# Causal linear attention followed by a chunked Mamba scan

A Trainium2 kernel in Tile, and a series of changes to it. Each change is traced through the code, then its result is given.

The kernel runs causal linear attention with a residual per sample into the DRAM tiles `x1`, then four Mamba blocks per sample, which two `Stream` objects work through in jobs of 384 columns and eight slots each. The traces take `L` = 2304, so `NC` is 6. `slot(k)` is the main loop: GpSimd weighs and VectorE scans the `u` tiles, ScalarE makes the decays, TensorE gathers into PSUM, and DMAs go out on the sync queue. Attention, job preparation and the hand-over `pass_on` are Python generators whose stages `beside` slips into each slot's two halves, `"a"` and `"b"`. The counter `banks` keeps at most three `ps1` tiles open in code order. Tile derives all semaphores from tile accesses, and a tile that reuses a slot waits for the slot's earlier tile to be released.

## The inputs

The reference program's inputs, by name, type and shape:

~~~text
x: float32 [8, 512, 48, 48]
L0_conv_Wq: float32 [512, 512]
L0_conv_bq: float32 [512]
L0_conv_Wkv: float32 [1024, 512]
L0_conv_bkv: float32 [1024]
L1_conv_in_proj_w: float32 [4, 512, 128]
L1_conv_conv_w: float32 [4, 256, 4]
L1_conv_conv_b: float32 [4, 256]
L1_conv_x_proj_w: float32 [4, 40, 256]
L1_conv_dt_proj_w: float32 [4, 256, 8]
L1_conv_dt_proj_b: float32 [4, 256]
L1_conv_A_log: float32 [4, 256, 16]
L1_conv_D: float32 [4, 256]
L1_conv_out_proj_w: float32 [4, 128, 256]
~~~

## The kernel

This version passes the check below.

~~~python
from contextlib import ExitStack
import numpy as np
import concourse.bass as bass
import concourse.tile as tile
from concourse import mybir
from concourse._compat import with_exitstack
F32 = mybir.dt.float32
AF = mybir.ActivationFunctionType
ALU = mybir.AluOpType
AX = mybir.AxisListType
PSUM = bass.MemoryType.PSUM
DRAM = bass.MemoryType.DRAM
P = 128
T = 128
LC = 384
NG = 2
SLOTS = 8
BANKS = 3
LEAD = 8
AHEAD = 20
C_ID, C_MASK, C_GRP, C_ALL, C_TRI, C_SEL, C_BC = 0, 128, 256, 384, 512, 640, 672
C_REP = C_BC + 512
C_SUM = C_REP + 256
C_END = C_SUM + 64
def constants():
    c = np.zeros((P, C_END), np.float32)
    p = np.arange(P)
    c[:, C_ID : C_ID + P] = p[:, None] == p[None, :]
    c[:, C_MASK : C_MASK + P] = p[:, None] <= p[None, :]
    c[:, C_GRP : C_GRP + P] = np.where(p[:, None] // 16 == p[None, :] // 16, 1.0 / 16.0, 0.0)
    same = p[:, None] % 64 == p[None, :] % 64
    c[:, C_ALL : C_ALL + P] = same
    c[:, C_TRI : C_TRI + P] = same & (p[:, None] // 64 <= p[None, :] // 64)
    for t in range(4):
        for half in range(2):
            head = 2 * t + half
            c[half * 64 : half * 64 + 64, C_SEL + t * 8 + head] = 1.0
            c[head, C_BC + t * P + half * 64 : C_BC + t * P + half * 64 + 64] = 1.0
    for g in range(2):
        c[:, C_REP + g * P : C_REP + (g + 1) * P] = p[:, None] == 64 * g + p[None, :] % 64
    c[:, C_SUM : C_SUM + 64] = p[:, None] % 64 == p[None, :64]
    return c
@with_exitstack
def attention_then_mamba_kernel(
    ctx: ExitStack,
    tc: tile.TileContext,
    x: bass.AP,
    consts: bass.AP,
    wqkv: bass.AP,
    bqk: bass.AP,
    bv: bass.AP,
    win: bass.AP,
    wconv: bass.AP,
    bconv: bass.AP,
    wxp: bass.AP,
    wdt: bass.AP,
    bdt: bass.AP,
    alog: bass.AP,
    dskip: bass.AP,
    wout: bass.AP,
    out: bass.AP,
):
    nc = tc.nc
    B, _, L = x.shape
    NS = 16
    NC = L // LC
    assert L % LC == 0 and LC % T == 0
    cpool = ctx.enter_context(tc.tile_pool(name="consts", bufs=1))
    wpool = ctx.enter_context(tc.tile_pool(name="weights", bufs=1))
    apool = ctx.enter_context(tc.tile_pool(name="attention", bufs=1))
    mpool = ctx.enter_context(tc.tile_pool(name="mamba", bufs=2))
    small = ctx.enter_context(tc.tile_pool(name="small", bufs=2))
    dpool = ctx.enter_context(tc.tile_pool(name="scratch", bufs=4, space=DRAM))
    ps1 = ctx.enter_context(tc.tile_pool(name="ps1", bufs=BANKS, space=PSUM))
    psa = ctx.enter_context(tc.tile_pool(name="psa", bufs=2, space=PSUM))
    psx = ctx.enter_context(tc.tile_pool(name="psx", bufs=1, space=PSUM))
    psy = ctx.enter_context(tc.tile_pool(name="psy", bufs=1, space=PSUM))
    cst = cpool.tile([P, C_END], F32, name="cst")
    nc.sync.dma_start(out=cst, in_=consts)
    ident = cst[:, C_ID : C_ID + P]
    mask = cst[:, C_MASK : C_MASK + P]
    grp = cst[:, C_GRP : C_GRP + P]
    k_all = cst[:, C_ALL : C_ALL + P]
    k_tri = cst[:, C_TRI : C_TRI + P]
    hsel = cst[:, C_SEL : C_SEL + 32].rearrange("p (t m) -> p t m", t=4)
    hbc = cst[0:8, C_BC : C_BC + 512].rearrange("p (t m) -> p t m", t=4)
    rep = cst[:, C_REP : C_REP + 256].rearrange("p (g m) -> p g m", g=2)
    pair_sum = cst[:, C_SUM : C_SUM + 64]
    wq_sb = cpool.tile([P, 4, 1536], F32, name="wq_sb")
    for kt in range(4):
        nc.sync.dma_start(out=wq_sb[:, kt, :], in_=wqkv[kt * P : (kt + 1) * P, :])
    bqk_sb = cpool.tile([P, 8], F32, name="bqk_sb")
    nc.sync.dma_start(out=bqk_sb, in_=bqk)
    bv_sb = cpool.tile([P, 512], F32, name="bv_sb")
    nc.sync.dma_start(out=bv_sb, in_=bv.to_broadcast([P, 512]))
    power = cpool.tile([P, 4], F32, name="power")
    nc.gpsimd.memset(power, -0.5)
    banks = [0]
    def bank(name):
        banks[0] += 1
        assert banks[0] <= BANKS, name
        return ps1.tile([P, 512], F32, tag="bank", name=name)
    def free(n=1):
        banks[0] -= n
    def group_norm(stats, name, bufs, result):
        yield "a", 1, 0
        mv = small.tile([P, 4, 2], F32, tag="mv", name=f"mv_{name}", bufs=1)
        for ct in range(4):
            nc.vector.bn_aggr(mv[:, ct, :], stats[:, ct].rearrange("p c s -> p (c s)"))
        mean_ps = bank(f"gm_{name}")
        nc.tensor.matmul(mean_ps[:, 0:4], grp, mv[:, :, 0], start=True, stop=True)
        yield "a", 1, 0
        gm = small.tile([P, 3, 4], F32, tag="gm", name=f"gm_{name}", bufs=1)
        nc.vector.tensor_copy(gm[:, 0, :], mean_ps[:, 0:4])
        free()
        nc.vector.tensor_sub(gm[:, 1, :], mv[:, :, 0], gm[:, 0, :])
        nc.vector.tensor_mul(gm[:, 2, :], gm[:, 1, :], gm[:, 1, :])
        nc.vector.tensor_add(gm[:, 2, :], gm[:, 2, :], mv[:, :, 1])
        var_ps = bank(f"gv_{name}")
        nc.tensor.matmul(var_ps[:, 0:4], grp, gm[:, 2, :], start=True, stop=True)
        yield "a", 0, 0
        nc.vector.tensor_scalar_add(gm[:, 2, :], var_ps[:, 0:4], 1e-5)
        free()
        norm = small.tile([P, 3, 4], F32, tag=f"norm{name[0]}", name=f"norm_{name}", bufs=bufs)
        nc.gpsimd.tensor_tensor(norm[:, 0, :], gm[:, 2, :], power, ALU.pow)
        yield "a", 0, 0
        nc.vector.scalar_tensor_tensor(
            norm[:, 1, :], gm[:, 0, :], -1.0, norm[:, 0, :], ALU.mult, ALU.mult
        )
        nc.vector.scalar_tensor_tensor(
            norm[:, 2, :], gm[:, 1, :], float(L), norm[:, 0, :], ALU.mult, ALU.mult
        )
        result.append(norm)
    done = {}
    def attention(b):
        xv = x[b].rearrange("(t p) l -> p t l", p=P)
        x1 = dpool.tile([512, L], F32, tag="x1", name=f"x1_{b}", bufs=B)
        x1v = x1.rearrange("(t p) l -> p t l", p=P)
        stats = small.tile([P, 4, L // T, 6], F32, tag="stats", name=f"stats_a{b}", bufs=1)
        def load(c, what):
            xa = apool.tile([P, 4, LC], F32, tag="xa", name=f"{what}_{b}_{c}", bufs=2)
            nc.sync.dma_start(out=xa, in_=xv[:, :, c * LC : (c + 1) * LC])
            return xa
        nxt = load(0, "xs")
        for c in range(NC):
            yield "a", 0, 0
            xa, nxt = nxt, (load(c + 1, "xs") if c + 1 < NC else load(0, "xn"))
            for ct in range(4):
                nc.vector.bn_stats(stats[:, ct, c, :], xa[:, ct, :])
        result = []
        yield from group_norm(stats[:, :, 0:NC], f"a{b}", 1, result)
        norm = result.pop()
        stats = small.tile([P, 4, L // T, 6], F32, tag="stats", name=f"stats_m{b}", bufs=1)
        S = apool.tile([P, 4, P], F32, tag="S", name=f"S_{b}")
        nc.gpsimd.memset(S, 0.0)
        def finish(xr, ops, ds, i):
            nc.vector.tensor_add(xr, xr, ops)
            free()
            if ds is not None:
                for par in range(2):
                    h = slice(par * 64, par * 64 + 64)
                    nc.vector.tensor_add(S[h, :, h], S[h, :, h], ds[h, :, h])
                free()
            for ct in range(4):
                nc.vector.bn_stats(stats[:, ct, i, :], xr[:, ct, :])
            nc.sync.dma_start(out=x1v[:, :, i * T : (i + 1) * T], in_=xr)
        last = None
        for c in range(NC):
            n = f"{b}_{c}"
            yield "a", 0, 0
            xn = nxt
            if last is not None:
                finish(*last)
                last = None
            for ct in range(4):
                nc.gpsimd.tensor_scalar(
                    xn[:, ct, :],
                    xn[:, ct, :],
                    norm[:, 0, ct : ct + 1],
                    norm[:, 1, ct : ct + 1],
                    ALU.mult,
                    ALU.add,
                )
            fs = [apool.tile([P, 4, LC], F32, tag=f"f{j}", name=f"f{j}_{n}") for j in range(2)]
            qT, kT = fs
            before = None
            for j in range(2):
                for o in range(4):
                    if before:
                        yield "a", 0, 0
                        nc.vector.scalar_tensor_tensor(*before)
                        free()
                    yield "a+", 1, 8
                    ps = bank(f"qk{j}_{o}_{n}")[:, 0:LC]
                    for kt in range(4):
                        nc.tensor.matmul(
                            ps,
                            wq_sb[:, kt, j * 512 + o * P : j * 512 + (o + 1) * P],
                            xn[:, kt, :],
                            start=(kt == 0),
                            stop=(kt == 3),
                        )
                    yield "b", 0, 0
                    bias = bqk_sb[:, j * 4 + o : j * 4 + o + 1]
                    ex = apool.tile([P, 512], F32, tag="ex", name=f"ex{j}_{o}_{n}", bufs=4)[:, 0:LC]
                    nc.scalar.activation(ex, ps, AF.Exp, bias=bias)
                    nc.scalar.activation(ps, ps, AF.Relu, bias=bias)
                    before = (fs[j][:, o, :], ex, 1.0, ps, ALU.min, ALU.add)
            pr = []
            def heads(os):
                kcs = []
                for o in os:
                    kc = bank(f"kc{o}_{n}")[:, 0:LC]
                    for u in range(o + 1):
                        nc.tensor.matmul(
                            kc,
                            k_tri if u == o else k_all,
                            kT[:, u, :],
                            start=(u == 0),
                            stop=(u == o),
                        )
                    kcs.append((o, kc))
                return kcs
            def products(kcs):
                for o, kc in kcs:
                    p_ = apool.tile([P, 512], F32, tag="ex", name=f"pr{o}_{n}", bufs=4)[:, 0:LC]
                    nc.vector.tensor_mul(p_, qT[:, o, :], kc)
                    free()
                    pr.append(p_)
            yield "a", 0, 0
            nc.vector.scalar_tensor_tensor(*before)
            free()
            yield "a+", 2, 6
            kcs = heads([0, 1])
            yield "a", 0, 0
            products(kcs)
            yield "a+", 1, 6
            kcs = heads([2])
            yield "a", 0, 0
            products(kcs)
            yield "a+", 1, 8
            kcs = heads([3])
            yield "a", 0, 0
            products(kcs)
            yield "a+", 1, 8
            den = bank(f"den_{n}")
            for o in range(4):
                nc.tensor.matmul(
                    den[0:8, 0:LC], hsel[:, o, :], pr[o], start=(o == 0), stop=(o == 3)
                )
            yield "a", 0, 0
            rd = small.tile([8, LC], F32, tag="rd", name=f"rd_{n}", bufs=1)
            nc.vector.tensor_scalar_add(rd, den[0:8, 0:LC], 1e-10)
            free()
            nc.vector.reciprocal(rd, rd)
            rbs = []
            for o in range(4):
                if o == 0:
                    yield "b", 2, 4
                elif o == 2:
                    yield "a", 0, 0
                    for v_, rb in rbs:
                        nc.vector.tensor_mul(v_, v_, rb)
                        free()
                    rbs = []
                    yield "a+", 2, 4
                rb = bank(f"rb{o}_{n}")[:, 0:LC]
                nc.tensor.matmul(rb, hbc[:, o, :], rd, start=True, stop=True)
                rbs.append((qT[:, o, :], rb))
            for i in range(c * (LC // T), (c + 1) * (LC // T)):
                n = f"{b}_{i}"
                cols = slice(i * T, (i + 1) * T)
                sub = slice(i * T - c * LC, (i + 1) * T - c * LC)
                yield "a", 0, 0
                for v_, rb in rbs:
                    nc.vector.tensor_mul(v_, v_, rb)
                    free()
                rbs = []
                if last is not None:
                    finish(*last)
                    last = None
                yield "a+", 1, 8
                xr = apool.tile([P, 4, T], F32, tag="xr", name=f"xr_{n}")
                nc.sync.dma_start(out=xr, in_=xv[:, :, cols])
                vps = bank(f"v_{n}")
                for kt in range(4):
                    nc.tensor.matmul(
                        vps,
                        xn[:, kt, sub],
                        wq_sb[:, kt, 1024:1536],
                        start=(kt == 0),
                        stop=(kt == 3),
                    )
                more = i + 1 < L // T
                yield "a", 0, 0
                v = apool.tile([P, 512], F32, tag="v", name=f"vs_{n}")
                nc.vector.tensor_add(v, vps, bv_sb)
                free()
                yield "a+", 2 + more, 6
                scs = [bank(f"sc{par}_{n}").rearrange("p (o t) -> p o t", o=4) for par in range(2)]
                for o in range(4):
                    for par in range(2):
                        rows = slice(par * 64, par * 64 + 64)
                        nc.tensor.matmul(
                            scs[par][:, o, :], kT[rows, o, sub], qT[rows, o, sub], start=True, stop=True
                        )
                if more:
                    klp = bank(f"klp_{n}").rearrange("p (o t) -> p o t", o=4)
                    for o in range(4):
                        nc.tensor.transpose(klp[:, o, :], kT[:, o, sub], ident)
                yield "b", 0, 0
                if more:
                    kl = apool.tile([P, 4, P], F32, tag="kl", name=f"kl_{n}")
                    nc.scalar.copy(kl, klp)
                    free()
                sm = []
                for par in range(2):
                    m = apool.tile([P, 512], F32, tag="ex", name=f"sm{par}_{n}", bufs=4)
                    m = m.rearrange("p (o t) -> p o t", o=4)
                    nc.vector.tensor_mul(m, scs[par], mask.unsqueeze(1).to_broadcast([P, 4, T]))
                    sm.append(m)
                free(2)
                yield "a", 1 + more, 10
                ops = bank(f"o_{n}").rearrange("p (o t) -> p o t", o=4)
                for o in range(4):
                    nc.tensor.matmul(ops[:, o, :], S[:, o, :], qT[:, o, sub], start=True, stop=False)
                    for par in range(2):
                        head = 2 * o + par
                        nc.tensor.matmul(
                            ops[par * 64 : par * 64 + 64, o, :],
                            v[:, head * 64 : head * 64 + 64],
                            sm[par][:, o, :],
                            start=False,
                            stop=True,
                        )
                ds = None
                if more:
                    ds = bank(f"ds_{n}").rearrange("p (o t) -> p o t", o=4)
                    for o in range(4):
                        nc.tensor.matmul(
                            ds[:, o, :], kl[:, o, :], v[:, o * P : (o + 1) * P], start=True, stop=True
                        )
                last = xr, ops, ds, i
                if c + 1 < NC and i % (LC // T) == 1:
                    nxt = load(c + 1, "xn")
        yield "a", 0, 0
        finish(*last)
        yield from group_norm(stats, f"m{b}", 5, result)
        done[b] = x1, result[0]
    class Stream:
        def __init__(self, z, samples):
            self.z, self.samples = z, samples
            self.xi = cpool.tile([P, 3 + L], F32, name=f"xi_{z}")
            nc.gpsimd.memset(self.xi[:, 0:3], 0.0)
            self.b = None
            self.block = -1
            self.ready = 0
        def load(self, x1, s, c, tag):
            t = mpool.tile([P, LC], F32, tag=tag, name=f"{tag}_{self.n}_{c}")
            nc.sync.dma_start(out=t, in_=x1[s * P : (s + 1) * P, c * LC : (c + 1) * LC])
            return t
        def weights(self):
            n, z, s = self.n, self.z, self.s
            wi = wpool.tile([P, 512], F32, tag=f"wi{z}", name=f"wi_{n}")
            nc.sync.dma_start(out=wi, in_=win[s])
            wk = wpool.tile([P, 4, 256], F32, tag=f"wk{z}", name=f"wk_{n}")
            nc.sync.dma_start(
                out=wk.rearrange("p k d -> p (k d)"), in_=wconv[s].to_broadcast([P, 1024])
            )
            wo = wpool.tile([P, 2, P], F32, tag=f"wo{z}", name=f"wo_{n}")
            nc.sync.dma_start(out=wo, in_=wout[s])
            wx = wpool.tile([P, 2, 40], F32, tag=f"wx{z}", name=f"wx_{n}")
            nc.sync.dma_start(out=wx, in_=wxp[s])
            wd = wpool.tile([64, 256], F32, tag=f"wd{z}", name=f"wd_{n}")
            nc.sync.dma_start(out=wd[32:40, :], in_=wdt[s])
            nc.sync.dma_start(out=wd[40:41, :], in_=bdt[s])
            pv = wpool.tile([P, 4], F32, tag=f"pv{z}", name=f"pv_{n}")
            nc.sync.dma_start(out=pv[:, 0:2], in_=bconv[s])
            nc.sync.dma_start(out=pv[:, 2:4], in_=dskip[s])
            av = wpool.tile([P, 4, NS // 2], F32, tag=f"av{z}", name=f"av_{n}")
            nc.sync.dma_start(out=av, in_=alog[s])
            dd = wpool.tile([P, 2, P], F32, tag=f"dd{z}", name=f"dd_{n}")
            self.w = wi, wk, wo, wx, wd, pv, dd, av
        def scale_weights(self):
            wi, wk, wo, wx, wd, pv, dd, av = self.w
            nc.scalar.activation(av, av, AF.Exp)
            for k in range(4):
                nc.gpsimd.tensor_tensor(wk[:, k, :], wk[:, k, :], wi[:, 0:256], ALU.mult)
            nc.gpsimd.tensor_scalar_mul(av, av, -1.0)
            for h in range(2):
                nc.gpsimd.tensor_scalar_mul(dd[:, h, :], ident, pv[:, 2 + h : 3 + h])
        def move_on(self):
            if self.b is not None and self.s < 3:
                self.s += 1
                self.fresh = False
            else:
                self.b, self.s = self.samples.pop(0), 0
                self.fresh = True
            self.ready = 0
            self.block += 1
            self.n = f"{self.b}_{self.s}"
            self.x1, self.norm = done[self.b]
            self.state = small.tile(
                [P, 2, NS // 2, 2], F32, tag=f"state{self.z}", name=f"state_{self.n}", bufs=1
            )
            self.fsum = small.tile([P, NC], F32, tag=f"fsum{self.z}", name=f"fsum_{self.n}", bufs=1)
            self.fm = dpool.tile([P, L], F32, tag="fm", name=f"fm_{self.n}")
            self.weights()
        def pass_on(self):
            xi = self.xi
            old = None
            if self.b is not None:
                old = self.b, self.s, self.n, self.x1, self.norm, self.fm
                wt = small.tile([P, 4], F32, tag="wt", name=f"wt_{self.n}")
                nc.vector.tensor_copy(wt[:, 2:3], self.sums)
                nc.vector.tensor_reduce(wt[:, 3:4], self.fsum, AX.X, ALU.add)
            last = old is not None and old[1] == 3 and not self.samples
            if not last:
                while not (self.b is not None and self.s < 3) and self.samples[0] not in done:
                    yield "wait", 0, 0
                self.move_on()
            x1, norm, s = self.x1, self.norm, self.s
            if old is not None:
                yield "b", 0, 0
                nc.scalar.activation(wt[:, 0:2], wt[:, 2:4], AF.Exp, scale=-1.0 / L)
                yield "a", 0, 0
                nc.vector.tensor_scalar_add(wt[:, 0:2], wt[:, 0:2], 1.0)
                nc.vector.reciprocal(wt[:, 0:2], wt[:, 0:2])
            else:
                yield "a", 0, 0
            if not last:
                if self.fresh:
                    self.sums = norm[:, 2, 0:1]
                else:
                    sums = small.tile([P, 2], F32, tag="sums", name=f"sums_{self.n}", bufs=3)
                    nc.vector.scalar_tensor_tensor(
                        sums[:, 0:1], wt[:, 2:3], wt[:, 0:1], norm[:, 2, s : s + 1], ALU.mult, ALU.add
                    )
                    nc.vector.scalar_tensor_tensor(
                        sums[:, 1:2], wt[:, 3:4], wt[:, 1:2], sums[:, 0:1], ALU.mult, ALU.add
                    )
                    self.sums = sums[:, 1:2]
            def loads(c):
                fu = xb = xa = None
                cols = slice(c * LC, (c + 1) * LC)
                if not last:
                    xb = self.load(x1, s, c, "xb")
                if old is not None:
                    fu = mpool.tile([P, LC], F32, tag="fu", name=f"fu_{old[2]}_{c}")
                    nc.sync.dma_start(out=fu, in_=old[5][:, cols])
                    xa = mpool.tile([P, LC], F32, tag="xo", name=f"xo_{old[2]}_{c}")
                    nc.sync.dma_start(out=xa, in_=old[3][old[1] * P : (old[1] + 1) * P, cols])
                return fu, xb, xa
            now, store = loads(0), None
            yield "b", 0, 0
            if not last:
                self.scale_weights()
            for c in range(NC):
                cols, icols = slice(c * LC, (c + 1) * LC), slice(3 + c * LC, 3 + (c + 1) * LC)
                fu, xb, xa = now
                normed = dict(bias=norm[:, 1, s : s + 1], scale=norm[:, 0, s : s + 1])
                if old is not None:
                    nc.scalar.activation(fu, fu, AF.Copy, scale=wt[:, 1:2])
                if old is None:
                    nc.scalar.activation(xi[:, icols], xb, AF.Identity, **normed)
                elif not last and not self.fresh:
                    nc.scalar.activation(xb, xb, AF.Identity, **normed)
                yield "a", 0, 0
                if store is not None:
                    nc.sync.dma_start(**store)
                    store = None
                if c + 1 < NC:
                    now = loads(c + 1)
                if old is not None:
                    nc.vector.scalar_tensor_tensor(
                        fu, xi[:, icols], wt[:, 0:1], fu, ALU.mult, ALU.add
                    )
                yield "b", 0, 0
                if old is not None:
                    if not last and self.fresh:
                        nc.scalar.activation(xi[:, icols], xb, AF.Identity, **normed)
                    elif not last:
                        nc.gpsimd.tensor_tensor(xi[:, icols], xb, fu, ALU.add)
                    nc.gpsimd.tensor_tensor(xa, xa, fu, ALU.add)
                    store = dict(out=out[old[0], old[1] * P : (old[1] + 1) * P, cols], in_=xa)
                self.ready = c + 1
            if store is not None:
                yield "a", 0, 0
                nc.sync.dma_start(**store)
    class Job:
        def __init__(self, stream, index, start):
            self.stream, self.block, self.c, self.start = stream, index // NC, index % NC, start
            self.B, self.C, self.dr = {}, {}, {}
        def prepare(self):
            st, c = self.stream, self.c
            n = self.n = f"{st.n}_{c}"
            self.w = wi, wk, wo, wx, wd, pv, dd, av = st.w
            self.state, self.fsum, self.fm = st.state, st.fsum, st.fm
            xi, c0 = st.xi, c * LC
            def conv(h):
                xc = bank(f"xc_{n}_{h}")[:, 0:LC]
                for k in range(4):
                    nc.tensor.matmul(
                        xc,
                        wk[:, k, h * P : (h + 1) * P],
                        xi[:, c0 + k : c0 + k + LC],
                        start=(k == 0),
                        stop=(k == 3),
                    )
                return xc
            def gate(h):
                zp = bank(f"z_{n}_{h}")[:, 0:LC]
                nc.tensor.matmul(
                    zp,
                    wi[:, 256 + h * P : 256 + (h + 1) * P],
                    xi[:, c0 + 3 : c0 + 3 + LC],
                    start=True,
                    stop=True,
                )
                return zp
            yield "a", 1, 8
            xc0 = conv(0)
            yield "a", 2, 10
            xc1 = conv(1)
            zp0 = gate(0)
            yield "b", 0, 2
            xs = self.xs = mpool.tile([P, 2, LC], F32, tag="xs", name=f"xs_{n}")
            sz = self.sz = mpool.tile([P, 2, LC], F32, tag="sz", name=f"sz_{n}")
            nc.scalar.activation(xs[:, 0, :], xc0, AF.Silu, bias=pv[:, 0:1])
            free()
            zp1 = gate(1)
            nc.scalar.activation(xs[:, 1, :], xc1, AF.Silu, bias=pv[:, 1:2])
            nc.scalar.activation(sz[:, 0, :], zp0, AF.Silu)
            nc.scalar.activation(sz[:, 1, :], zp1, AF.Silu)
            free(3)
            yield "a", 1, 4
            dps = bank(f"dbc_{n}")
            for h in range(2):
                nc.tensor.matmul(
                    dps[0:40, 0:LC], wx[:, h, :], xs[:, h, :], start=(h == 0), stop=(h == 1)
                )
            dbc = mpool.tile([64, LC], F32, tag="dbc", name=f"dbcs_{n}")
            nc.gpsimd.memset(dbc[32:64, :], 1.0)
            yield "b", 0, 0
            nc.scalar.copy(dbc[0:40, :], dps[0:40, 0:LC])
            free()
            yield "a", 2, 4
            scr = dpool.tile([2 * NS, LC], F32, tag="scr", name=f"scr_{n}")
            nc.sync.dma_start(out=scr, in_=dbc[0 : 2 * NS, :])
            vps = []
            for h in range(2):
                vp = bank(f"v_{n}_{h}")[:, 0:LC]
                nc.tensor.matmul(
                    vp, wd[32:41, h * P : (h + 1) * P], dbc[32:41, :], start=True, stop=True
                )
                vps.append(vp)
            yield "b", 0, 0
            delta = mpool.tile([P, 2, LC], F32, tag="delta", name=f"delta_{n}", bufs=1)
            for h in range(2):
                nc.scalar.activation(delta[:, h, :], vps[h], AF.Softplus)
            free(2)
            yield "a", 0, 0
            dscr = dpool.tile([256, LC], F32, tag="dscr", name=f"dscr_{n}")
            nc.sync.dma_start(out=dscr.rearrange("(h p) l -> p h l", h=2), in_=delta)
            self.dx = mpool.tile([P, 2, LC], F32, tag="dx", name=f"dx_{n}")
            nc.gpsimd.tensor_tensor(self.dx, delta, xs, ALU.mult)
            src = scr.rearrange("(q i m f) l -> q m i (f l)", q=4, m=2, i=2)
            dsrc = dscr.rearrange("(h g d) l -> h d g l", h=2, g=2)
            def steps(h):
                t = mpool.tile([P, 2, LC], F32, tag="dr", name=f"dr_{n}_{h}", bufs=3)
                for i in range(2):
                    nc.sync.dma_start(out=t[i * 64 : i * 64 + 64], in_=dsrc[h])
                self.dr[h] = t
            def rows(m, q):
                t = mpool.tile([P, NG, LC], F32, tag="BC"[m], name=f"{'BC'[m]}_{n}_{q}", bufs=4)
                for i in range(2):
                    nc.sync.dma_start(
                        out=t[i * 64 : i * 64 + 64].rearrange("p j l -> p (j l)"),
                        in_=src[q, m, i].partition_broadcast(64),
                    )
                (self.B, self.C)[m][q] = t
            yield "a", 0, 0
            yield self.start - 4, 0, 0
            rows(0, 0)
            yield self.start - 3, 0, 0
            steps(0)
            rows(0, 1)
            self.prepared = True
            yield self.start - 2, 0, 0
            rows(1, 0)
            rows(0, 2)
            yield self.start - 1, 0, 0
            rows(1, 1)
            rows(0, 3)
            yield self.start, 0, 0
            rows(1, 2)
            steps(1)
            yield self.start + 1, 0, 0
            rows(1, 3)
        prepared = closed = False
        def inputs(self, h):
            self.dxp = psx.tile([P, 2, 512], F32, tag="dxp", name=f"dxp_{self.n}_{h}")
            for g in range(2):
                nc.tensor.matmul(
                    self.dxp[:, g, 0:LC], rep[:, g, :], self.dx[:, h, :], start=True, stop=True
                )
        def skip(self, h):
            self.yp = psy.tile([P, 512], F32, tag="yp", name=f"yp_{self.n}_{h}")
            nc.tensor.matmul(
                self.yp[:, 0:LC], self.w[6][:, h, :], self.xs[:, h, :], start=True, stop=False
            )
        def product(self, s):
            shape = [P, NG, 2, LC]
            u = mpool.tile(shape, F32, tag="u", name=f"u_{self.n}_{s}", bufs=4)
            nc.vector.tensor_mul(
                u,
                self.B[s % 4].unsqueeze(2).to_broadcast(shape),
                self.dxp[:, :, 0:LC].unsqueeze(1).to_broadcast(shape),
            )
            return u
        def decay(self, s, i):
            h, q, j, g = s // 4, s % 4 * NG, i // 2, i % 2
            dA = psa.tile([P, 512], F32, tag="dA", name=f"dA_{self.n}_{s}_{i}")
            nc.scalar.activation(
                dA[:, 0:LC],
                self.dr[h][:, g, :],
                AF.Exp,
                scale=self.w[7][:, 2 * h + g, q + j : q + j + 1],
            )
            return dA
        def scan(self, s, i, u, dA):
            h, q, j, g = s // 4, s % 4 * NG, i // 2, i % 2
            nc.vector.tensor_tensor_scan(
                u[:, j, g, :],
                dA[:, 0:LC],
                u[:, j, g, :],
                self.state[:, h, q + j, g : g + 1] if self.c else 0.0,
                ALU.mult,
                ALU.add,
            )
        def weigh(self, s, u):
            h, q = s // 4, s % 4 * NG
            if self.c + 1 < NC:
                nc.gpsimd.tensor_copy(self.state[:, h, q : q + NG, :], u[:, :, :, LC - 1])
            nc.gpsimd.tensor_tensor(
                u, u, self.C[s % 4].unsqueeze(2).to_broadcast([P, NG, 2, LC]), ALU.mult
            )
        def gather(self, s, u):
            for j in range(NG):
                for g in range(2):
                    nc.tensor.matmul(
                        self.yp[g * 64 : g * 64 + 64, 0:LC],
                        pair_sum,
                        u[:, j, g, :],
                        start=False,
                        stop=(s % 4 == 3 and j == NG - 1),
                    )
        def gated(self, h):
            if h == 0:
                self.yz = mpool.tile([P, 2, LC], F32, tag="yz", name=f"yz_{self.n}", bufs=1)
            nc.vector.tensor_mul(self.yz[:, h, :], self.yp[:, 0:LC], self.sz[:, h, :])
        def project(self):
            self.xm = bank(f"xm_{self.n}")
            for h in range(2):
                nc.tensor.matmul(
                    self.xm[:, 0:LC],
                    self.w[2][:, h, :],
                    self.yz[:, h, :],
                    start=(h == 0),
                    stop=(h == 1),
                )
        def maximum(self):
            c = self.c
            fg = mpool.tile([P, LC], F32, tag="fg", name=f"fg_{self.n}", bufs=1)
            nc.vector.scalar_tensor_tensor(
                fg,
                self.xm[:, 0:LC],
                1.0,
                self.stream.xi[:, 3 + c * LC : 3 + (c + 1) * LC],
                ALU.mult,
                ALU.max,
                accum_out=self.fsum[:, c : c + 1],
            )
            free()
            nc.sync.dma_start(out=self.fm[:, c * LC : (c + 1) * LC], in_=fg)
    streams = [Stream(z, list(range(z, B, 2))) for z in range(2)]
    ALONE = NC + 4
    turns = [1, 0, 1, 0, 1, 1, 0, 1, 0, 1, 0, 0]
    total = 4 * NC * (B // 2)
    jobs, count = [], [0, 0]
    while min(count) < total:
        z = 0 if len(jobs) < ALONE else turns[(len(jobs) - ALONE) % len(turns)]
        if count[z] == total:
            z = 1 - z
        jobs.append(Job(streams[z], count[z], len(jobs) * SLOTS))
        count[z] += 1
    slots = SLOTS * len(jobs)
    class Task:
        def __init__(self, gen):
            self.gen, self.stages = gen, 0
            self.need = next(gen, None)
        def step(self):
            self.stages += 1
            self.need = next(self.gen, None)
        def fits(self):
            return self.need is None or banks[0] + self.need[1] <= BANKS
        def due(self, half, k):
            when = self.need[0]
            if isinstance(when, int):
                return k >= when
            return when == "wait" or when[0] == half or half is None
        def run(self, half, k):
            first = True
            while self.need is not None and self.fits() and self.due(half, k):
                when = self.need[0]
                if not first and not (isinstance(when, int) or when[-1] == "+"):
                    break
                self.step()
                first = False
                if when == "wait":
                    break
        def finish(self):
            while self.need is not None:
                self.step()
    first = Task(attention(0))
    first.finish()
    pieces = first.stages
    Task(streams[0].pass_on()).finish()
    later = Task(stage for b in range(1, B) for stage in attention(b))
    starts = [0] * B
    for z in range(2):
        own = [j.start for j in jobs if j.stream is streams[z]]
        for m, b in enumerate(range(z, B, 2)):
            starts[b] = own[m * 4 * NC]
    ends = [t - AHEAD for t in starts]
    pace = max((b - 1) / (ends[b] - ends[1]) for b in range(2, B))
    def due(k):
        if k < ends[1]:
            return pieces * (k + 1) / ends[1]
        return pieces * (1 + pace * (k + 1 - ends[1]))
    def finale(job):
        yield "b", 1, 4
        job.project()
        yield "a", 0, 0
        job.maximum()
        if job.c == NC - 1:
            yield from job.stream.pass_on()
    tasks = []
    begun = 0
    def begin(latest):
        nonlocal begun
        for st in streams:
            if st.block < 0 and st.samples[0] in done:
                tasks.append(Task(st.pass_on()))
        while (
            begun < len(jobs)
            and jobs[begun].start <= latest
            and jobs[begun].stream.block == jobs[begun].block
            and jobs[begun].stream.ready > jobs[begun].c
        ):
            tasks.append(Task(jobs[begun].prepare()))
            begun += 1
    def beside(half, k):
        begin(k + LEAD)
        loose = k < ends[1]
        ran = False
        if not loose and later.need is not None and later.stages < due(k):
            if later.need[1] <= 0 and later.due(half, k):
                later.step()
                ran = True
        held = False
        for t in tasks:
            held = held or not t.fits()
            t.run(half, k)
        tasks[:] = [t for t in tasks if t.need is not None]
        while later.need is not None and later.stages < due(k):
            when, n, _ = later.need
            if n > 0 and held or not later.fits():
                break
            if not loose and not (later.due(half, k) and (not ran or when[-1] == "+")):
                break
            later.step()
            ran = True
    def hurry(k, ready):
        for _ in range(1000):
            begin(k)
            if ready():
                break
            moved = False
            for t in tasks:
                if t.need is not None and t.fits():
                    t.step()
                    moved = True
            if not moved:
                assert later.need is not None and later.fits()
                later.step()
            tasks[:] = [t for t in tasks if t.need is not None]
        assert ready()
    def at(k):
        return jobs[k // SLOTS], k % SLOTS
    def apart(k):
        return k % SLOTS == 0 and k > 0 and at(k)[0].c == 0 and at(k)[0].stream is at(k - 1)[0].stream
    us, decays, waiting = {}, [], []
    def close(k):
        job = at(k)[0]
        waiting.clear()
        job.gather(SLOTS - 1, us.pop(k))
        job.gated(1)
        job.closed = True
        tasks.insert(0, Task(finale(job)))
    def prime(k):
        job, s = at(k)
        hurry(k, lambda: job.prepared)
        job.inputs(0)
        us[k] = job.product(s)
        for i in range(2):
            decays.append(job.decay(s, i))
    def slot(k):
        job, s = at(k)
        end = k + 1 == slots or apart(k + 1)
        if not end:
            j, r = at(k + 1)
            us[k + 1] = j.product(r)
        before = jobs[k // SLOTS - 1] if k >= SLOTS else None
        if s == 1 and before is not None and not before.closed:
            before.gated(1)
            tasks.insert(0, Task(finale(before)))
        elif s == 5:
            job.gated(0)
        beside("a", k)
        for i in range(4):
            job.scan(s, i, us[k], decays.pop(0))
            if i < 2:
                decays.append(job.decay(s, i + 2))
            elif not end:
                j, r = at(k + 1)
                decays.append(j.decay(r, i - 2))
            if i == 1:
                if s in (1, 5):
                    job.skip(s // 4)
                elif s == 2:
                    job.inputs(1)
                elif s == 6 and k + 2 < slots and not apart(k + 2):
                    j = at(k + 2)[0]
                    if not j.prepared:
                        hurry(k + 2, lambda: j.prepared)
                    j.inputs(0)
                beside("b", k)
        if waiting:
            waiting.pop()()
        u = us[k]
        job.weigh(s, u)
        waiting.append(lambda: at(k)[0].gather(s, us.pop(k)))
        if end:
            close(k)
            if k + 1 < slots:
                prime(k + 1)
            else:
                hurry(slots, lambda: not tasks)
    prime(0)
    for k in range(slots):
        slot(k)
def kernel(
    x,
    L0_conv_Wq,
    L0_conv_bq,
    L0_conv_Wkv,
    L0_conv_bkv,
    L1_conv_in_proj_w,
    L1_conv_conv_w,
    L1_conv_conv_b,
    L1_conv_x_proj_w,
    L1_conv_dt_proj_w,
    L1_conv_dt_proj_b,
    L1_conv_A_log,
    L1_conv_D,
    L1_conv_out_proj_w,
):
    import concourse.bacc as bacc
    from concourse.bass_utils import run_bass_kernel_spmd
    def lay(a):
        return np.ascontiguousarray(a)
    def halves(a):
        a = np.asarray(a)
        return lay(np.swapaxes(a.reshape((4, 2, P) + a.shape[2:]), 1, 2))
    x = np.asarray(x)
    B, C, H, W = x.shape
    wq, wkv = np.asarray(L0_conv_Wq), np.asarray(L0_conv_Wkv)
    bq, bkv = np.asarray(L0_conv_bq), np.asarray(L0_conv_bkv)
    wxp = np.asarray(L1_conv_x_proj_w)
    bc_rows = [
        8 + 16 * m + 2 * (q + j) + i
        for q in range(0, 8, NG)
        for i in range(2)
        for m in range(2)
        for j in range(NG)
    ]
    ins = {
        "x": lay(x.reshape(B, C, H * W)),
        "consts": constants(),
        "wqkv": lay(np.concatenate([wq, wkv], axis=0).T),
        "bqk": lay(np.concatenate([bq, bkv[:512]]).reshape(8, P).T),
        "bv": lay(bkv[512:].reshape(1, 512)),
        "win": lay(np.swapaxes(np.asarray(L1_conv_in_proj_w), 1, 2)),
        "wconv": lay(np.swapaxes(np.asarray(L1_conv_conv_w), 1, 2).reshape(4, 1, 1024)),
        "bconv": halves(L1_conv_conv_b),
        "wxp": halves(np.swapaxes(np.concatenate([wxp[:, bc_rows], wxp[:, :8]], axis=1), 1, 2)),
        "wdt": lay(np.swapaxes(np.asarray(L1_conv_dt_proj_w), 1, 2)),
        "bdt": lay(np.asarray(L1_conv_dt_proj_b).reshape(4, 1, 256)),
        "alog": lay(
            np.asarray(L1_conv_A_log).reshape(4, 4, 64, 8, 2).transpose(0, 4, 2, 1, 3).reshape(4, P, 4, 8)
        ),
        "dskip": halves(L1_conv_D),
        "wout": halves(np.swapaxes(np.asarray(L1_conv_out_proj_w), 1, 2)),
    }
    nc = bacc.Bacc("TRN2", target_bir_lowering=False, num_devices=1)
    arrays = {f"in_{k}": v for k, v in ins.items()}
    args = [
        nc.dram_tensor(k, v.shape, mybir.dt.from_np(v.dtype), kind="ExternalInput").ap()
        for k, v in arrays.items()
    ]
    args.append(nc.dram_tensor("out_0", (B, C, H * W), F32, kind="ExternalOutput").ap())
    with tile.TileContext(nc) as tc:
        attention_then_mamba_kernel(tc, *args)
    r = run_bass_kernel_spmd(nc, [arrays], core_ids=[0])
    return r.results[0]["out_0"].reshape(B, C, H, W)
~~~

## The check

Each version is built for the chip and then run in the instruction-level simulator with its race detector on. The run must end, and the outputs must be finite and agree with the reference within bounds. A version can fail by a data race (a PSUM bank conflict among them), a semaphore race, a deadlock, NaN or inf, wrong values, a read of memory that it has not written, or a refusal by the build. The simulator fills memory that was never written with NaN and refuses most reads of bytes that still belong to an earlier tile. Tile gives a tile its slot at its first write; tiles of one tag take their slots in the order in which the code first writes them, while other ready work may be reordered; a deadlock over slots is found when the kernel is built.

## Change 1, to the kernel above

~~~diff
--- before.py
+++ after.py
@@ -858,8 +858,11 @@
             else:
                 hurry(slots, lambda: not tasks)
     prime(0)
-    for k in range(slots):
+    for k in range(ends[1]):
         slot(k)
+    with tc.manual_schedule():
+        for k in range(ends[1], slots):
+            slot(k)
 def kernel(
     x,
     L0_conv_Wq,
~~~

The change splits the main loop at `ends[1]` and issues the remaining `slot(k)` calls inside `tc.manual_schedule()`. Two things are to be checked: whether every tile first written inside the block takes a slot whose last accessor stands earlier in the code, and whether tiles live across the boundary, such as those in `us`, `decays` and unfinished `tasks`, keep their dependencies and releases.

Job 10 is stream 1's first, so `ends[1]` is 80 - 20 = 60. At its strictest `tc.manual_schedule()` issues the slots from 60 on exactly in code order, and that case is traced. `assert banks[0] <= BANKS` keeps at most three `ps1` tiles open, and each `free()` stands behind the last reader. `decays` holds two `dA` tiles, and a `scan` pops one before the next `decay`. Slot k has `u` of k - 1, k and k + 1 open, three of four. `LEAD = 8` starts job j + 1's preparation in slot 0 of job j, so `sz` is written in the second half of slot 1 at the earliest. Its buffer was job j - 1's, whose `gated(1)` opens slot 1. The store of chunk c - 1 precedes `now = loads(c + 1)`, which takes its `xo` buffer. `dxp` and `yp` are rewritten below the `product` and `gated` calls that read them last, and `rows` replaces `B` and `C` below their last `product` and `weigh`. Each last accessor stands above the reuse.

`us[60]` and two `dA` tiles are made in slot 59, scanned in slot 60, and `u` is gathered in slot 61. The containers carry the same tiles, Tile takes dependencies from access history, and the sequence of `slot(k)` calls is unchanged. Every wait points backwards, so code order completes.

Verdict: it passes the check.

Result: the version passed the check.

## Change 2, on top of change 1

~~~diff
--- before.py
+++ after.py
@@ -136,7 +136,7 @@
         xv = x[b].rearrange("(t p) l -> p t l", p=P)
         x1 = dpool.tile([512, L], F32, tag="x1", name=f"x1_{b}", bufs=B)
         x1v = x1.rearrange("(t p) l -> p t l", p=P)
-        stats = small.tile([P, 4, L // T, 6], F32, tag="stats", name=f"stats_a{b}", bufs=1)
+        stats = small.tile([P, 4, NC, 6], F32, tag="stats", name=f"stats_a{b}", bufs=1)
         def load(c, what):
             xa = apool.tile([P, 4, LC], F32, tag="xa", name=f"{what}_{b}_{c}", bufs=2)
             nc.sync.dma_start(out=xa, in_=xv[:, :, c * LC : (c + 1) * LC])
@@ -148,9 +148,9 @@
             for ct in range(4):
                 nc.vector.bn_stats(stats[:, ct, c, :], xa[:, ct, :])
         result = []
-        yield from group_norm(stats[:, :, 0:NC], f"a{b}", 1, result)
+        yield from group_norm(stats, f"a{b}", 1, result)
         norm = result.pop()
-        stats = small.tile([P, 4, L // T, 6], F32, tag="stats", name=f"stats_m{b}", bufs=1)
+        stats = small.tile([P, 4, L // T, 6], F32, tag="stats1", name=f"stats_m{b}", bufs=1)
         S = apool.tile([P, 4, P], F32, tag="S", name=f"S_{b}")
         nc.gpsimd.memset(S, 0.0)
         def finish(xr, ops, ds, i):
@@ -280,7 +280,7 @@
                     finish(*last)
                     last = None
                 yield "a+", 1, 8
-                xr = apool.tile([P, 4, T], F32, tag="xr", name=f"xr_{n}")
+                xr = apool.tile([P, 4, T], F32, tag="xr", name=f"xr_{n}", bufs=2)
                 nc.sync.dma_start(out=xr, in_=xv[:, :, cols])
                 vps = bank(f"v_{n}")
                 for kt in range(4):
@@ -448,10 +448,10 @@
                 if old is not None:
                     fu = mpool.tile([P, LC], F32, tag="fu", name=f"fu_{old[2]}_{c}")
                     nc.sync.dma_start(out=fu, in_=old[5][:, cols])
-                    xa = mpool.tile([P, LC], F32, tag="xo", name=f"xo_{old[2]}_{c}")
+                    xa = mpool.tile([P, LC], F32, tag="xo", name=f"xo_{old[2]}_{c}", bufs=1)
                     nc.sync.dma_start(out=xa, in_=old[3][old[1] * P : (old[1] + 1) * P, cols])
                 return fu, xb, xa
-            now, store = loads(0), None
+            now = loads(0)
             yield "b", 0, 0
             if not last:
                 self.scale_weights()
@@ -466,9 +466,6 @@
                 elif not last and not self.fresh:
                     nc.scalar.activation(xb, xb, AF.Identity, **normed)
                 yield "a", 0, 0
-                if store is not None:
-                    nc.sync.dma_start(**store)
-                    store = None
                 if c + 1 < NC:
                     now = loads(c + 1)
                 if old is not None:
@@ -482,11 +479,10 @@
                     elif not last:
                         nc.gpsimd.tensor_tensor(xi[:, icols], xb, fu, ALU.add)
                     nc.gpsimd.tensor_tensor(xa, xa, fu, ALU.add)
-                    store = dict(out=out[old[0], old[1] * P : (old[1] + 1) * P, cols], in_=xa)
+                    nc.sync.dma_start(
+                        out=out[old[0], old[1] * P : (old[1] + 1) * P, cols], in_=xa
+                    )
                 self.ready = c + 1
-            if store is not None:
-                yield "a", 0, 0
-                nc.sync.dma_start(**store)
     class Job:
         def __init__(self, stream, index, start):
             self.stream, self.block, self.c, self.start = stream, index // NC, index % NC, start
@@ -795,7 +791,7 @@
                 assert later.need is not None and later.fits()
                 later.step()
             tasks[:] = [t for t in tasks if t.need is not None]
-        assert ready()
+        assert ready(), (k, [(t.need, t.gen) for t in tasks], [(x.block, x.ready, x.b) for x in streams], begun, list(done), later.stages, pieces, ends, banks)
     def at(k):
         return jobs[k // SLOTS], k % SLOTS
     def apart(k):
@@ -860,7 +856,7 @@
     prime(0)
     for k in range(ends[1]):
         slot(k)
-    with tc.manual_schedule():
+    if True:
         for k in range(ends[1], slots):
             slot(k)
 def kernel(
~~~

The change separates the `stats` tags, gives `xr` two buffers and `xo` one, stores `xa` right after its add, and replaces `tc.manual_schedule()` with `if True`. Two things are to be checked: whether the `xo` load in `loads(c + 1)` can wait for chunk `c`'s add and store without those waiting on it, and whether all SBUF pools together fit a partition.

`now = loads(c + 1)` writes the `xo` tile of chunk c + 1 while chunk c holds the only buffer. Chunk c's add `nc.gpsimd.tensor_tensor(xa, xa, fu, ALU.add)` reads its own `xa` and `fu`. That `fu` comes from `wt`, `xi` and a load issued one chunk earlier, and the store reads only `xa`. None of these needs the waiting load, and under `if True` Tile may place the add and store first, so this wait clears.

The pools, padded to 32 bytes per tile, take per partition: `consts` 51200 bytes, `weights` 2 x 9696 = 19392, `attention` 40960 + 2048 = 43008 with the second `xr`, and `mamba` 96768 - 1536 = 95232 with one `xo`. That is 208832. The Trainium skill, page "SBUF — State Buffer", gives about 208 KiB usable on trn2, 212992 bytes, so no more than about 4160 remain. `small` now needs `stats` 576, `stats1` 1728, `rd` 1536, the norms 384 and 576 for the rest: 4800. The pool does not fit, and the build cannot place it.

Verdict: the build refuses it.

Result: the version was refused by the build.

~~~text
ValueError: Not enough space for pool "small" with 4.6875 kb per partition, max_allocated=0 in MemoryType.SB. There was 3.90625 kb per partition left
  Pool allocated at kernel.py:72
  line 923, in kernel: attention_then_mamba_kernel(tc, *args)
~~~

## Change 3, to the kernel above

~~~diff
--- before.py
+++ after.py
@@ -280,7 +280,7 @@
                     finish(*last)
                     last = None
                 yield "a+", 1, 8
-                xr = apool.tile([P, 4, T], F32, tag="xr", name=f"xr_{n}")
+                xr = apool.tile([P, 4, T], F32, tag="xr", name=f"xr_{n}", bufs=2)
                 nc.sync.dma_start(out=xr, in_=xv[:, :, cols])
                 vps = bank(f"v_{n}")
                 for kt in range(4):
~~~

The change gives the `xr` tag in `apool` two buffers instead of one, so a residual tile can be loaded while the previous one is in use. Two things are to be checked: whether the SBUF pools still fit a partition with another `[P, 4, T]` F32 buffer, and whether each `xr` slot is reused only after `finish` has added, measured and stored its earlier tile.

Per partition and padded to 32 bytes, `consts` takes 51200 bytes: `cst` 6016, `wq_sb` 24576, `bv_sb` 2048, two `xi` of 9248 and two small tiles of 32. `weights` takes 9696 for each of two streams, 19392. `mamba` takes 96768, of which the four `u` buffers are 24576. `attention` took 40960, and a second `[P, 4, T]` F32 buffer adds 4 x 128 x 4 = 2048, making 43008.

The sum is 210368. The Trainium skill, page "SBUF — State Buffer", gives about 208 KiB usable per partition on trn2, which is 212992, so no more than about 2624 bytes remain. `small` needs `stats` 1728, `rd` 1536, `norma` and `normm` 384, and 576 for the others: 4224. The last SBUF pool is at least about 1600 bytes short.

For reuse, `finish(*last)` adds, measures and stores the old `xr` in an `"a"` stage that stands before the next load's `yield "a+", 1, 8`. That order is right with either count, so only space decides, and the build refuses the pool.

Verdict: the build refuses it.

Result: the version was refused by the build.

~~~text
ValueError: Not enough space for pool "small" with 4.125 kb per partition, max_allocated=0 in MemoryType.SB. There was 2.40625 kb per partition left
  Pool allocated at kernel.py:72
  line 924, in kernel: attention_then_mamba_kernel(tc, *args)
~~~

## Change 4, on top of change 1

~~~diff
--- before.py
+++ after.py
@@ -136,7 +136,7 @@
         xv = x[b].rearrange("(t p) l -> p t l", p=P)
         x1 = dpool.tile([512, L], F32, tag="x1", name=f"x1_{b}", bufs=B)
         x1v = x1.rearrange("(t p) l -> p t l", p=P)
-        stats = small.tile([P, 4, L // T, 6], F32, tag="stats", name=f"stats_a{b}", bufs=1)
+        stats = small.tile([P, 4, NC, 6], F32, tag="stats", name=f"stats_a{b}", bufs=1)
         def load(c, what):
             xa = apool.tile([P, 4, LC], F32, tag="xa", name=f"{what}_{b}_{c}", bufs=2)
             nc.sync.dma_start(out=xa, in_=xv[:, :, c * LC : (c + 1) * LC])
@@ -482,11 +482,10 @@
                     elif not last:
                         nc.gpsimd.tensor_tensor(xi[:, icols], xb, fu, ALU.add)
                     nc.gpsimd.tensor_tensor(xa, xa, fu, ALU.add)
-                    store = dict(out=out[old[0], old[1] * P : (old[1] + 1) * P, cols], in_=xa)
+                    nc.sync.dma_start(
+                        out=out[old[0], old[1] * P : (old[1] + 1) * P, cols], in_=xa
+                    )
                 self.ready = c + 1
-            if store is not None:
-                yield "a", 0, 0
-                nc.sync.dma_start(**store)
     class Job:
         def __init__(self, stream, index, start):
             self.stream, self.block, self.c, self.start = stream, index // NC, index % NC, start
@@ -795,7 +794,7 @@
                 assert later.need is not None and later.fits()
                 later.step()
             tasks[:] = [t for t in tasks if t.need is not None]
-        assert ready()
+        assert ready(), (k, [(t.need, t.gen) for t in tasks], [(x.block, x.ready, x.b) for x in streams], begun, list(done), later.stages, pieces, ends, banks)
     def at(k):
         return jobs[k // SLOTS], k % SLOTS
     def apart(k):
~~~

The change shapes `stats_a` with `NC` entries, issues the output store directly after the `xa` add instead of a stage later, and adds an assertion message. Two things are to be checked: whether under `tc.manual_schedule()` each `xo` slot's store precedes in code the load that reuses it, and whether the two differently shaped `stats` tiles share one slot without overlapping lifetimes.

In `pass_on`, `now = loads(c + 1)` stands in the `"a"` stage of chunk c, and the new `nc.sync.dma_start(` follows the add in the `"b"` stage. `xo` has two buffers, so the load for c + 1 takes chunk c - 1's, and that chunk's add and store stand one iteration higher. The last chunk is also stored inside the loop, and `store` stays `None`, so the remaining test issues nothing. Block ends of the two streams lie at least four jobs, 32 slots, apart, while a chunk loop of two stages per chunk spans about six slots. The store thus precedes the reuse in code order.

`stats_a` is now 4 x 6 x 6 x 4 = 576 bytes and `stats_m` 1728. A tag takes its largest tile, so the slot keeps its size. `group_norm(stats[:, :, 0:NC], f"a{b}", 1, result)` reads all six entries and is run to its end by `yield from` before `finish` first writes `stats_m`. The second `group_norm` reads `stats_m` before `attention` reaches its next sample. The lifetimes do not overlap.

Verdict: it passes the check.

Result: the version passed the check.

## Change 5, on top of change 4

~~~diff
--- before.py
+++ after.py
@@ -148,9 +148,9 @@
             for ct in range(4):
                 nc.vector.bn_stats(stats[:, ct, c, :], xa[:, ct, :])
         result = []
-        yield from group_norm(stats[:, :, 0:NC], f"a{b}", 1, result)
+        yield from group_norm(stats, f"a{b}", 1, result)
         norm = result.pop()
-        stats = small.tile([P, 4, L // T, 6], F32, tag="stats", name=f"stats_m{b}", bufs=1)
+        stats = small.tile([P, 4, L // T, 6], F32, tag="stats1", name=f"stats_m{b}", bufs=1)
         S = apool.tile([P, 4, P], F32, tag="S", name=f"S_{b}")
         nc.gpsimd.memset(S, 0.0)
         def finish(xr, ops, ds, i):
@@ -448,10 +448,10 @@
                 if old is not None:
                     fu = mpool.tile([P, LC], F32, tag="fu", name=f"fu_{old[2]}_{c}")
                     nc.sync.dma_start(out=fu, in_=old[5][:, cols])
-                    xa = mpool.tile([P, LC], F32, tag="xo", name=f"xo_{old[2]}_{c}")
+                    xa = mpool.tile([P, LC], F32, tag="xo", name=f"xo_{old[2]}_{c}", bufs=1)
                     nc.sync.dma_start(out=xa, in_=old[3][old[1] * P : (old[1] + 1) * P, cols])
                 return fu, xb, xa
-            now, store = loads(0), None
+            now = loads(0)
             yield "b", 0, 0
             if not last:
                 self.scale_weights()
@@ -466,9 +466,6 @@
                 elif not last and not self.fresh:
                     nc.scalar.activation(xb, xb, AF.Identity, **normed)
                 yield "a", 0, 0
-                if store is not None:
-                    nc.sync.dma_start(**store)
-                    store = None
                 if c + 1 < NC:
                     now = loads(c + 1)
                 if old is not None:
@@ -857,11 +854,8 @@
             else:
                 hurry(slots, lambda: not tasks)
     prime(0)
-    for k in range(ends[1]):
+    for k in range(slots):
         slot(k)
-    with tc.manual_schedule():
-        for k in range(ends[1], slots):
-            slot(k)
 def kernel(
     x,
     L0_conv_Wq,
~~~

The change gives `stats_m` its own tag, cuts `xo` to one buffer, deletes the unused `store` handling, and runs all slots in one loop without `tc.manual_schedule()`. Two things are to be checked: whether `stats` and `stats1` fit SBUF beside the other pools, and whether the `xo` load in `loads(c + 1)` can wait for chunk `c`'s add and store without blocking them.

Per partition, `consts` takes 51200 bytes, `weights` 19392 and `attention` 40960. `mamba` drops one 1536-byte `xo` buffer, from 96768 to 95232. `small` gains a second tag, `stats` at 576 beside `stats1` at 1728, and grows from 4224 to 4800. The sum is 211584, and 208 KiB is 212992, so by that approximate figure some 1400 bytes stay over and every pool fits.

The load of `xo` for c + 1 stands in the `"a"` stage, ahead of chunk c's add and store in `"b"`, and must wait for that store to release the buffer. The store needs the add. The add needs chunk c's `xa`, already loaded, and `fu`, made from `wt`, `xi` and an earlier load. `fu` has two buffers, and the one for c + 1 waits only for chunk c - 1's uses of that buffer. No tile in this chain is first written after the waiting load. With all slots in one plain loop Tile may place the add and store before that load, so the wait clears once per chunk, and each store writes its own columns of `out`.

Verdict: it passes the check.

Result: the version passed the check.

## Change 6, on top of change 4

~~~diff
--- before.py
+++ after.py
@@ -16,7 +16,7 @@
 NG = 2
 SLOTS = 8
 BANKS = 3
-LEAD = 8
+LEAD = 9
 AHEAD = 20
 C_ID, C_MASK, C_GRP, C_ALL, C_TRI, C_SEL, C_BC = 0, 128, 256, 384, 512, 640, 672
 C_REP = C_BC + 512
@@ -148,9 +148,9 @@
             for ct in range(4):
                 nc.vector.bn_stats(stats[:, ct, c, :], xa[:, ct, :])
         result = []
-        yield from group_norm(stats[:, :, 0:NC], f"a{b}", 1, result)
+        yield from group_norm(stats, f"a{b}", 1, result)
         norm = result.pop()
-        stats = small.tile([P, 4, L // T, 6], F32, tag="stats", name=f"stats_m{b}", bufs=1)
+        stats = small.tile([P, 4, L // T, 6], F32, tag="stats1", name=f"stats_m{b}", bufs=1)
         S = apool.tile([P, 4, P], F32, tag="S", name=f"S_{b}")
         nc.gpsimd.memset(S, 0.0)
         def finish(xr, ops, ds, i):
@@ -451,7 +451,7 @@
                     xa = mpool.tile([P, LC], F32, tag="xo", name=f"xo_{old[2]}_{c}")
                     nc.sync.dma_start(out=xa, in_=old[3][old[1] * P : (old[1] + 1) * P, cols])
                 return fu, xb, xa
-            now, store = loads(0), None
+            now = loads(0)
             yield "b", 0, 0
             if not last:
                 self.scale_weights()
@@ -466,9 +466,6 @@
                 elif not last and not self.fresh:
                     nc.scalar.activation(xb, xb, AF.Identity, **normed)
                 yield "a", 0, 0
-                if store is not None:
-                    nc.sync.dma_start(**store)
-                    store = None
                 if c + 1 < NC:
                     now = loads(c + 1)
                 if old is not None:
@@ -524,7 +521,7 @@
             zp0 = gate(0)
             yield "b", 0, 2
             xs = self.xs = mpool.tile([P, 2, LC], F32, tag="xs", name=f"xs_{n}")
-            sz = self.sz = mpool.tile([P, 2, LC], F32, tag="sz", name=f"sz_{n}")
+            sz = self.sz = mpool.tile([P, 2, LC], F32, tag="sz", name=f"sz_{n}", bufs=3)
             nc.scalar.activation(xs[:, 0, :], xc0, AF.Silu, bias=pv[:, 0:1])
             free()
             zp1 = gate(1)
~~~

The change raises `LEAD` to 9, gives `sz` three buffers, moves `stats_m` to tag `stats1`, and deletes the unused `store` handling. Two things are to be checked: whether the pools fit an SBUF partition with the third `sz` buffer and `stats1`, and whether under `tc.manual_schedule()` every tile `prepare` writes a slot earlier reuses storage whose last reader stands before it in code.

In `mamba`, `sz` is `[P, 2, LC]` F32, 3072 bytes, and a third buffer lifts the pool from 96768 to 99840. `xo` keeps its two buffers. With `consts` at 51200, `weights` at 2 x 9696 = 19392 and `attention` at 40960, the four pools take 211392 bytes per partition. The Trainium skill, page "SBUF — State Buffer", gives about 208 KiB usable on trn2, 212992, so no more than about 1600 remain. `small` holds `stats` 576, `stats1` 1728, `rd` 1536, the norms 384 and 576 for the rest, together 4800. It lacks at least about 3200 bytes.

For the second place, `LEAD = 9` starts the preparation of job j + 1 in slot 7 of job j - 1, so `sz` is written in the second half of slot 0 of job j at the earliest. With three buffers it takes job j - 2's, whose `gated(1)` stood in slot 1 of job j - 1. `xs` takes job j - 1's buffer, last read by the `skip` call of slot 5 there. These stand earlier in code, so space alone decides, and the build refuses `small`.

Verdict: the build refuses it.

Result: the version was refused by the build.

~~~text
ValueError: Not enough space for pool "small" with 4.6875 kb per partition, max_allocated=0 in MemoryType.SB. There was 1.40625 kb per partition left
  Pool allocated at kernel.py:72
  line 923, in kernel: attention_then_mamba_kernel(tc, *args)
~~~

## Change 7, on top of change 4

~~~diff
--- before.py
+++ after.py
@@ -16,7 +16,7 @@
 NG = 2
 SLOTS = 8
 BANKS = 3
-LEAD = 8
+LEAD = 9
 AHEAD = 20
 C_ID, C_MASK, C_GRP, C_ALL, C_TRI, C_SEL, C_BC = 0, 128, 256, 384, 512, 640, 672
 C_REP = C_BC + 512
@@ -148,9 +148,9 @@
             for ct in range(4):
                 nc.vector.bn_stats(stats[:, ct, c, :], xa[:, ct, :])
         result = []
-        yield from group_norm(stats[:, :, 0:NC], f"a{b}", 1, result)
+        yield from group_norm(stats, f"a{b}", 1, result)
         norm = result.pop()
-        stats = small.tile([P, 4, L // T, 6], F32, tag="stats", name=f"stats_m{b}", bufs=1)
+        stats = small.tile([P, 4, L // T, 6], F32, tag="stats1", name=f"stats_m{b}", bufs=1)
         S = apool.tile([P, 4, P], F32, tag="S", name=f"S_{b}")
         nc.gpsimd.memset(S, 0.0)
         def finish(xr, ops, ds, i):
@@ -448,10 +448,10 @@
                 if old is not None:
                     fu = mpool.tile([P, LC], F32, tag="fu", name=f"fu_{old[2]}_{c}")
                     nc.sync.dma_start(out=fu, in_=old[5][:, cols])
-                    xa = mpool.tile([P, LC], F32, tag="xo", name=f"xo_{old[2]}_{c}")
+                    xa = mpool.tile([P, LC], F32, tag="xo", name=f"xo_{old[2]}_{c}", bufs=1)
                     nc.sync.dma_start(out=xa, in_=old[3][old[1] * P : (old[1] + 1) * P, cols])
                 return fu, xb, xa
-            now, store = loads(0), None
+            now = loads(0)
             yield "b", 0, 0
             if not last:
                 self.scale_weights()
@@ -466,9 +466,6 @@
                 elif not last and not self.fresh:
                     nc.scalar.activation(xb, xb, AF.Identity, **normed)
                 yield "a", 0, 0
-                if store is not None:
-                    nc.sync.dma_start(**store)
-                    store = None
                 if c + 1 < NC:
                     now = loads(c + 1)
                 if old is not None:
@@ -859,7 +856,7 @@
     prime(0)
     for k in range(ends[1]):
         slot(k)
-    with tc.manual_schedule():
+    if True:
         for k in range(ends[1], slots):
             slot(k)
 def kernel(
~~~

The change raises `LEAD` to 9, cuts `xo` to one buffer, gives `stats_m` its own tag, deletes the unused `store` handling, and replaces `tc.manual_schedule()` with `if True`. Two things are to be checked: whether `prepare`'s earlier `sz` write can wait for the older job's `gated(1)` without a cycle, and whether the `xo` load for `c + 1` can wait for chunk `c`'s store.

With `LEAD = 9` the preparation of job j + 1 begins in slot 7 of job j - 1. `conv(0)` runs there, `conv(1)` and `gate(0)` in slot 0 of job j, and `sz` can be written in that slot's second half. Its buffer belongs to job j - 1, whose `gated(1)` stands later, in slot 1. That call reads `yp` and the old `sz` and writes `yz`. `yp` waits for the last gather, which needs `u`, `C` and scans of job j - 1. `zp0` and `zp1` hold two `ps1` banks meanwhile, but `yp`, `dA` and `dxp` lie in `psy`, `psa` and `psx`. Nothing in the chain waits for the new `sz`, and under `if True` Tile may run it first.

The `xo` load for c + 1 waits for chunk c's store. That store needs the add of `xa` and `fu`, whose inputs `wt`, `xi` and both loads precede the waiting load, so it clears too. `mamba` is 1536 bytes smaller and `small` 576 larger, 211584 bytes in all, below 208 KiB.

Verdict: it passes the check.

Result: the version passed the check.
